# A change to a kernel

A Trainium2 kernel in raw Bass. Each change is traced through the code before it is run; then its result is given, and at the end why.

## The inputs

From the reference program:

~~~python
kernel_name = 'mk_sandwich_d1_jaxref_r4_9dda8c'
~~~

The reference program's inputs, by name, type and shape:

~~~text
L0_attn_x: float32 [1, 4096, 256]
L0_attn_ln1_g: float32 [256]
L0_attn_ln1_b: float32 [256]
L0_attn_ln2_g: float32 [256]
L0_attn_ln2_b: float32 [256]
L0_attn_att_mix_k: float32 [1, 1, 256]
L0_attn_att_mix_v: float32 [1, 1, 256]
L0_attn_att_mix_r: float32 [1, 1, 256]
L0_attn_time_decay: float32 [256]
L0_attn_time_first: float32 [256]
L0_attn_Wk: float32 [256, 256]
L0_attn_Wv: float32 [256, 256]
L0_attn_Wr: float32 [256, 256]
L0_attn_Wo: float32 [256, 256]
L0_attn_ffn_mix_k: float32 [1, 1, 256]
L0_attn_ffn_mix_r: float32 [1, 1, 256]
L0_attn_Wk_ffn: float32 [1024, 256]
L0_attn_Wr_ffn: float32 [256, 256]
L0_attn_Wv_ffn: float32 [256, 1024]
L0_ffn_w1s: float32 [256, 1024]
L0_ffn_w2s: float32 [256, 1024]
L0_ffn_w3s: float32 [1024, 256]
L0_ffn_W1: float32 [8, 256, 1024]
L0_ffn_W2: float32 [8, 256, 1024]
L0_ffn_W3: float32 [8, 1024, 256]
L0_ffn_Wg: float32 [256, 8]
~~~

## The kernel

This version passes the check below. Parts that the changes do not touch are left out, as marked.

~~~python
from contextlib import ExitStack
import concourse.bass as bass
from concourse import mybir
F32 = mybir.dt.float32
F16 = mybir.dt.float16
I32 = mybir.dt.int32
U32 = mybir.dt.uint32
ALU = mybir.AluOpType
ACT = mybir.ActivationFunctionType
AX = mybir.AxisListType
P = 128
T = 4096
C = 256
CT = C // P
F = 1024
FT = F // P
E = 8
CH = 256
TT = CH // P
NC = T // CH
NS = (T + E * (P - 1)) // P
# ... lines 22 to 28 stand in the diff
KS = 64.0
# ... lines 30 to 36 stand in the diff
def build(nc, a):
    ctx = ExitStack()
    with ctx:
        def sb(name, shape, dt=F32):
            return ctx.enter_context(nc.sbuf_tensor(name, [P] + list(shape), dt))
# ... lines 42 to 44 left out
        def S(name):
            if name not in sems:
                sems[name] = ctx.enter_context(nc.semaphore(name))
            return sems[name]
# ... lines 49 to 52 left out
        w_fv = sb("w_fv", [2, FT, C], F16)
        w_gate = sb("w_gate", [2, CT, E], F16)
        arena = sb("arena", [16 * PIECE], F16)
        raw = [arena[:, b * 2 * PIECE:(b + 1) * 2 * PIECE].bitcast(F32) for b in range(3)]
        cut = [arena[:, b * 2 * PIECE:(b + 1) * 2 * PIECE].rearrange("p (h n) -> p h n", h=2) for b in (3, 4)]
        shared_w = arena[:, 10 * PIECE:].rearrange("p (m h n) -> p m h n", m=3, h=2)
# ... lines 59 to 69 stand in the diff
        below = sb("below", [P], F16)
        ones = sb("ones", [P], F16)
        tok = [TT, C]
# ... lines 73 to 80 stand in the diff
        delta = sb("delta", chan)
        delta2 = sb("delta2", chan)
# ... lines 83 to 94 stand in the diff
        rw_s = sb("rw_s", [2] + chan, F16)
        x2 = sb("x2", tok)
        gate_r = sb("gate_r", tok)
        relu_k = [sb(f"relu_k{b}", chan) for b in range(2)]
        zero_row = ex.rearrange("p n k c -> p (n k c)")[:, 0:ROW]
        mixed2 = relu_k
        kf_s = sb("kf_s", [2, FT, CH], F16)
# ... lines 102 to 108 stand in the diff
        logit = sb("logit", [TT, E])
# ... lines 110 to 124 left out
        zero_at = sb("zero_at", [E], I32)
# ... lines 126 to 141 stand in the diff
        yp = [ps(f"yp{b}", tok) for b in range(2)]
        x_tok = a["x"].rearrange("o (c t p) d -> (o c) p t d", c=NC, p=P)
        out_rows = a["out"].rearrange("o t d -> (o t) d")
        def tiles(w):
# ... lines 146 to 164 left out
        def own_pieces(when, i, part=0):
            return range(*when.get((i, part), (0, 0))) if isinstance(i, int) else ()
        def early_piece(i, p, h):
            return [(h - 1, 0 if p == 0 else 2)] if not isinstance(i, int) or 0 <= h - 1 < E else []
        def late_piece(i, p, h):
            return [(h - 1, 1)] if p == 0 and (not isinstance(i, int) or 0 <= h - 1 < E) else []
        def own_in_raw(b, until=N_OWN):
            return OWN_BUFFER[:until].count(b)
        def on(c):
            return not isinstance(c, int) or 0 <= c < NC
# ... lines 175 to 193 left out
                step(j, j % 2, j // 2)
# ... lines 195 to 201 stand in the diff
                src, k, width, _ = pieces[n]
                b = OWN_BUFFER[n]
                if b in OWN_BUFFER[:n]:
                    sp.wait_ge(S("piece_lo"), max(o for o in range(n) if OWN_BUFFER[o] == b) + 1)
# ... lines 206 to 220 left out
            def zeros_behind_tokens():
# ... lines 222 to 224 left out
                for e in range(E):
                    at = sp.value_load(zero_at[0:1, e:e + 1], min_val=0, max_val=E * REGION - n * P)
                    sp.dma_start(routed_rows[bass.ds(at, n * P)].rearrange("(n p) d -> p n d", p=P),
                                 zero_row.unsqueeze(1).broadcast_to([P, n, ROW])).then_inc(S("zeroed"), 16)
            def step(i, p, h):
# ... lines 230 to 236 stand in the diff
                    sp.dma_start(x_in[:], x_tok[bass.ds(i + 2, 1)]).then_inc(S("x_in"), 16)
                for e, m in early_piece(i + 1, 1 - p, h + p) + late_piece(i + 1, 1 - p, h + p):
# ... lines 239 to 250 left out
        def _(pe):
            def transposes(bank, src, done):
                for t in range(TT):
                    for k in range(CT):
                        m = pe.transpose(bank[:, k, t * P:(t + 1) * P], src[:, t, k * P:(k + 1) * P], ident[:])
                m.then_inc(S(done), 1)
            def channel_major(bank, weights, x, done):
                for j in range(2):
                    for k in range(CT):
# ... lines 260 to 268 stand in the diff
            pe.wait_ge(S("ident"), 2)
            def step(i, p, h):
                c0, c1, c2 = i, i - 1, i - 2
                def projection(m):
                    name = ("k", "v", "r")[m]
# ... lines 274 to 295 stand in the diff
                def ranks():
# ... lines 297 to 324 left out
                if on(c2):
# ... lines 326 to 328 left out
                    for t in range(TT):
                        for k in range(CT):
                            m = three(pe, tp[0][:, 0, t * E:(t + 1) * E],
# ... lines 332 to 339 stand in the diff
                    if at_step(i, 1):
# ... lines 341 to 345 left out
                        channel_mix_up(q)
# ... lines 347 to 362 stand in the diff
                    wait(pe, S("rw_lo"), c0 + 1)
                    wait(pe, S("sig"), c0)
                    token_major(yp[0], rw_s, lambda s, k: small["o"][:, s, k, :], CT, "wo_mm")
# ... lines 366 to 374 stand in the diff
                    wait(pe, S(f"slot_x_in{1 - b}"), 16 * (h + b + 1))
# ... lines 376 to 404 left out
        def _(act):
# ... lines 406 to 412 left out
            def expert_hi(e, m):
# ... lines 414 to 418 left out
                elif m == 1:
# ... lines 420 to 430 stand in the diff
                wait(act, S(halo), c)
                for k in range(CT):
                    act.activation(dst[:, k, 1:CH + 1], bank[:, k, :], ACT.Identity, bias=vec[:, b, k:k + 1],
                                   scale=vec[:, g, k:k + 1]).then_inc(S(done), 1)
            for n in own_pieces(OWN_HI, -2):
# ... lines 436 to 496 stand in the diff
                    mix2_hi(c1)
# ... lines 498 to 525 stand in the diff
                        wait(act, S(("k", "v", "r")[m] + "_mm"), i + 1)
                        act.activation(mix_s[m][:, 0], mixed[m][:], ACT.Copy).then_inc(S("mix_hi"), 1)
# ... lines 528 to 549 left out
            def load_weights(n, b, part, used, value):
                e = expert_of(n)
                fresh = None
                if not isinstance(n, int) or n >= 2:
                    fresh = e != expert_of(n - 2)
                wait(act, S(used), value)
                if part == 2:
                    dst, src = expert_w[b][:, 2], w_split[bass.ds(e, 1), :, 2]
                else:
                    def half(w):
                        return w.rearrange("p m h (k n) -> p (m h k) n", k=CT)[:, :, part * F // 2:(part + 1) * F // 2]
                    dst = half(expert_w[b][:, 0:2])
                    src = half(w_split[bass.ds(e, 1), :, 0:2].rearrange("e p m h n -> (e p) m h n"))
                act.dma_start(dst, src, cond=fresh).then_inc(S(f"slot_w{part}_{b}"), 16)
            def load_x(n, b):
                act.dma_start(slot_x[b], routed_rows[rows_of(n), XF:XF + C]).then_inc(S(f"slot_x_in{b}"), 16)
            def first_slots():
                act.wait_ge(S("slot_table"), 2)
# ... lines 568 to 581 stand in the diff
                    wait(act, S("slot_t"), j + 2)
                    act.activation(slot_xs[1 - b][:, 0], tp[1 - b][:, :, 0:P], ACT.Copy).then_inc(S("slot_x_hi"), 1)
# ... lines 584 to 606 left out
        def _(dve):
            def held(sem, value):
                wait(dve, sem, value)
                if not isinstance(value, int):
# ... lines 611 to 616 stand in the diff
                dve.scalar_tensor_tensor(out=dst[:, 1, :], in0=own_raw[OWN_BUFFER[n]][:, 0:k * width],
                                         scalar=WS, in1=dst[:, 0, :], op0=ALU.mult,
                                         op1=ALU.subtract).then_inc(S("piece_lo"), 1)
            def expert_lo(e, m):
                wait(dve, S("expert_hi"), 3 * e + m + 1)
                dve.scalar_tensor_tensor(out=cut[m % 2][:, 1, :], in0=raw[m], scalar=WS, in1=cut[m % 2][:, 0, :],
                                         op0=ALU.mult, op1=ALU.subtract).then_inc(S(f"expert_lo{m}"), 1)
# ... lines 624 to 629 left out
            def normalized(dst, src, n, factor, done):
                for t in range(TT):
                    dve.tensor_scalar(dst[:, t, :], src[:, t, :], mv[n][:, t, 0:1], inv[n][:, factor, t:t + 1],
                                      ALU.subtract, ALU.mult).then_inc(S(done), 1)
            def ln0_moments(c):
                wait(dve, S("x_in"), 16 * (c + 1))
# ... lines 636 to 644 stand in the diff
                dve.tensor_copy(buf[b][:, :, 0:1], buf[1 - b][:, :, last:last + 1]).then_inc(S(done), 1)
# ... lines 646 to 662 left out
            def mix2_lo(c):
                for m in (1, 0):
                    wait(dve, S("mix2_hi"), 2 * c + 2 - m)
# ... lines 666 to 687 stand in the diff
                dve.tensor_tensor(dist[:], ex[:, E_KEEP], val[:], ALU.mult).then_inc(S("kept"), 1)
                for k in range(CT):
                    dve.tensor_tensor_scan(out=bb[:, k, 1:CH + 1], data0=ex[:, E_DECAY, k, :],
                                           data1=ex[:, E_KEEP, k, :], initial=bb[:, k, 0:1], op0=ALU.mult,
                                           op1=ALU.add).then_inc(S("bb"), 1)
            def recurrence_a(c):
                wait(dve, S("kept"), c + 1)
                for k in range(CT):
                    dve.tensor_tensor_scan(out=aa[:, k, 1:CH + 1], data0=ex[:, E_DECAY, k, :],
                                           data1=dist[:, k, :], initial=aa[:, k, 0:1], op0=ALU.mult,
                                           op1=ALU.add).then_inc(S("aa"), 1)
            def recurrence_den(c):
                wait(dve, S("bb"), CT * (c + 1))
                dve.tensor_tensor(den[:], ex[:, E_OLD], bb[:, :, 0:CH], ALU.mult).then_inc(S("denominator"), 1)
                wait(dve, S("denominator"), 4 * c + 1)
                dve.tensor_tensor(den[:], den[:], ex[:, E_NOW], ALU.add).then_inc(S("denominator"), 1)
                wait(dve, S("denominator"), 4 * c + 2)
                wait(dve, S("er"), c + 1)
                dve.scalar_tensor_tensor(out=er[:], in0=er[:], scalar=1.0, in1=den[:], op0=ALU.add,
# ... lines 707 to 709 left out
            def recurrence_num(c):
# ... lines 711 to 717 left out
                dve.tensor_tensor(val[:], val[:], er[:], ALU.mult).then_inc(S("rw"), 1)
            def rw_lo(c):
                wait(dve, S("rw_hi"), c + 1)
# ... lines 721 to 729 stand in the diff
                wait(dve, S("t2_mm"), c)
                normalized(normed2, x2, 1, 1, "normed2")
            def x3_moments(c):
                wait(dve, S("sig"), c + 1)
                wait(dve, S("fv_mm"), c + 1)
# ... lines 735 to 753 stand in the diff
                                      ALU.add).then_inc(S("ids"), 1)
# ... lines 755 to 797 left out
# ... lines 798 to 818 stand in the diff
                if on(c1):
                    halo(xn2T, c1, 1 - p, "halo2", "xn2T")
# ... lines 821 to 828 stand in the diff
# ... lines 829 to 833 left out
                for n in own_pieces(OWN_LO, i, 0):
# ... lines 835 to 848 stand in the diff
                if at_step(i, NC):
                    zeros_after()
                if at_step(i, NC + 1):
# ... lines 852 to 856 left out
                if on(c0):
# ... lines 858 to 884 stand in the diff
# ... lines 885 to 903 left out
            SLOTS, ENDS, GAP, TOKENS = range(4)
# ... lines 905 to 953 left out
            def slot_step(j, b, h):
                if is_slot(j - 2):
# ... lines 956 to 958 left out
# ... lines 959 to 966 stand in the diff
                    wait(dve, S("slot_x_hi"), j + 2)
                    dve.tensor_tensor(slot_xs[1 - b][:, 1], tp[1 - b][:, :, 0:P], slot_xs[1 - b][:, 0],
                                      ALU.subtract).then_inc(S("slot_x_lo"), 1)
# ... lines 970 to 988 left out
        def _(pool):
            def held(sem, value):
                wait(pool, sem, value)
                if not isinstance(value, int):
                    pool.tensor_tensor(hold_pool[:], eps[:, 0:1], eps[:, 1:2], ALU.add)
            pool.memset(ident[:], 0.0).then_inc(S("ident"), 1)
# ... lines 995 to 1008 stand in the diff
                    return
                pool.tensor_tensor(v[:, 1, :], v[:, 0, :], neg_half[:], ALU.pow).then_inc(s, 1)
                wait(pool, s, k + 2)
                pool.tensor_tensor(v[:, 2, :], v[:, 1, :], v[:, 1, :], ALU.mult).then_inc(s, 1)
# ... lines 1013 to 1029 stand in the diff
            pool.iota(region_row[:], [[0, TT], [REGION, E]], base=0, channel_multiplier=0,
# ... lines 1031 to 1042 left out
                               pattern=[[1, P]], channel_multiplier=-1).then_inc(S("triangle"), 1)
# ... lines 1044 to 1052 stand in the diff
                    pool.tensor_tensor(mix_s[m][:, 1], mixed[m][:], mix_s[m][:, 0],
                                       ALU.subtract).then_inc(S("mix_lo"), 1)
# ... lines 1055 to 1100 stand in the diff
                            out=routed_rows.rearrange("r (n d) -> (r n) d", n=3),
                            out_offset=bass.IndirectOffsetOnAxis(ap=part_of[:, part, t:t + 1], axis=0),
                            in_=rows[p][:, t, part * PART:(part + 1) * PART], in_offset=None).then_inc(S(done), 16)
# ... lines 1104 to 1168 left out
~~~

## The check

Each version is built for the chip and then run in the instruction-level simulator with its race detector on. The run must end, and the outputs must be finite and agree with the reference within bounds. A version can fail by a data race, a semaphore race, a deadlock, NaN or inf, wrong values, a read of memory that it has not written, or a refusal by the build. The simulator fills memory that was never written with NaN and refuses most reads of bytes that still belong to an earlier tile. The race detector takes semaphore waits and drains, with what follows from them, as order. Queue order serves between TensorE's matmuls and transposes, except in the row-tile case below; on another engine it does not order a compute instruction's write after an earlier compute instruction's read, whatever the distance. It also counts as data races, when nothing orders them, two engines on one PSUM bank and 32-partition quadrant, reads included; two matmuls from different row tiles of one tiling mode into one bank and quadrant; and two Pool instructions in which different Q7 cores both read or both write the same 16 partitions, the cores being counted from each operand's start partition. A wait on an engine's compute instruction covers its earlier compute instructions. Most reads of SBUF or PSUM bytes last written under another tensor's name are refused, padding included.

## Change 1, to the kernel above

~~~diff
--- before.py
+++ after.py
@@ -22,7 +22,7 @@
 REGION = T + CH + P
 PART = C + 4
 ROW = 3 * PART
-XF, SHARED, X1, ID = 0, PART, PART + C, PART + 2 * C
+XF, SHARED, X1, ID, OFF = 0, PART, PART + C, PART + 2 * C, PART + 2 * C + 1
 NO_TOKEN = 2 * T
 EPS = 1e-5
 WS = 64.0
@@ -30,7 +30,8 @@
 HS = 64.0
 PIECE = CT * F
 BIG = -1e38
-GUS = 4
+GUS = 2
+PAIRS = FT // 2
 def wait(eng, sem, value):
     if not isinstance(value, int) or value > 0:
         eng.wait_ge(sem, value)
@@ -59,11 +60,13 @@
         expert_w = [arena[:, b * 6 * PIECE:(b + 1) * 6 * PIECE].rearrange("p (m h n) -> p m h n", m=3, h=2)
                     for b in range(2)]
         ident = sb("ident", [P])
-        G1, B1, G2, B2, MK, MV, MR, FK, FR, TIME_DECAY, TIME_FIRST, DECAY, COLUMNS = range(13)
+        G1, B1, G2, B2, MK, MV, MR, FK, FR, TIME_DECAY, TIME_FIRST, DECAY, MINUS_FIRST, MINUS_DECAY, COLUMNS = range(15)
         vec = sb("vec", [COLUMNS, CT])
         neg_decay = sb("neg_decay", [CT, CH])
         neg_half = sb("neg_half", [TT])
         eps = sb("eps", [TT])
+        eps_ws = sb("eps_ws", [TT])
+        ws = sb("ws", [TT])
         iota_e = sb("iota_e", [E])
         iota_s = sb("iota_s", [NS, E])
         region_row = sb("region_row", [TT, E])
@@ -73,8 +76,8 @@
         chan = [CT, CH]
         x_in = sb("x_in", tok)
         x_res = sb("x_res", tok)
-        xa = [sb(f"xa{b}", tok) for b in range(2)]
-        normed = sb("normed", tok)
+        normed = [sb(f"normed{b}", tok) for b in range(2)]
+        spread = [sb(f"spread{b}", [TT]) for b in range(2)]
         normed2 = sb("normed2", tok)
         xnT = [sb(f"xnT{b}", [CT, CH + 1]) for b in range(2)]
         xn2T = [sb(f"xn2T{b}", [CT, CH + 1]) for b in range(2)]
@@ -83,12 +86,10 @@
         mixed = [sb(f"mixed{m}", chan) for m in range(3)]
         mix_s = [sb(f"mix_s{m}", [2] + chan, F16) for m in range(3)]
         mix2_s = [sb(f"mix2_s{m}", [2] + chan, F16) for m in range(2)]
-        key = sb("key", chan)
         val = sb("val", chan)
         er = sb("er", chan)
-        top = sb("top", [CT, CH + 1])
-        aa = sb("aa", [CT, CH + 1])
-        bb = sb("bb", [CT, CH + 1])
+        state = sb("state", [3, CT, CH + 1])
+        top, aa, bb = (state[:, n] for n in range(3))
         dist = sb("dist", chan)
         den, now = mixed[0:2]
         ex = sb("ex", [4, CT, CH])
@@ -102,7 +103,7 @@
         sh_s = sb("sh_s", [2, FT, CH], F16)
         rows = [sb(f"rows{b}", [TT, ROW]) for b in range(2)]
         xf_s = sb("xf_s", [2] + chan, F16)
-        gu = [sb(f"gu{b}", [CH]) for b in range(GUS)]
+        gu = [sb(f"gu{b}", [2, CH]) for b in range(GUS)]
         stats = [sb(f"stats{n}", [TT, 6]) for n in range(4)]
         mv = [sb(f"mv{n}", [TT, 2]) for n in range(4)]
         inv = [sb(f"inv{n}", [6, TT]) for n in range(4)]
@@ -126,16 +127,16 @@
         ones_row = sb("ones_row", [E])
         slot_f = sb("slot_f", [3, NS])
         behind, skipped = (b.rearrange("p k n -> p (k n)")[:, 0:NS * E].rearrange("p (s e) -> p s e", e=E)
-                           for b in (key, val))
+                           for b in (er, val))
         slot_expert = sb("slot_expert", [NS], I32)
         slot_row = sb("slot_row", [NS], I32)
-        slot_x = [normed[:, 0, :], normed2[:, 0, :]]
+        slot_x = [normed[0][:, 0, :], normed2[:, 0, :]]
         slot_rest = [rows[b][:, 1, SHARED:] for b in range(2)]
         slot_xs = [mix_s[b][:, :, :, 0:P] for b in range(2)]
         slot_g = [ex[:, b].rearrange("p k n -> p (k n)") for b in range(2)]
         slot_h = [kf_s[:, :, :, b * P:(b + 1) * P] for b in range(2)]
-        slot_sum = [xa[b][:, 0, :] for b in range(2)]
-        slot_out = [xa[b][:, 1, :] for b in range(2)]
+        slot_sum = [normed[1][:, b, :] for b in range(2)]
+        slot_out = [normed[0][:, 1, :], normed2[:, 1, :]]
         slot_id = [row_of[b][:, 0:1] for b in range(2)]
         tp = [ps(f"tp{b}", [CT, CH]) for b in range(2)]
         up = [ps(f"up{b}", [2, CH]) for b in range(4)]
@@ -195,7 +196,7 @@
         def is_slot(j):
             return not isinstance(j, int) or 0 <= j < NS
         block = ctx.enter_context(nc.Block())
-        E_NOW, E_KEEP, E_OLD, E_DECAY = range(4)
+        E_KEEP, E_DECAY, E_NOW, E_OLD = range(4)
         @block.sync
         def _(sp):
             def load_own(n):
@@ -230,7 +231,7 @@
                 for n in own_pieces(OWN_LOADS, i):
                     load_own(n)
                 if on(i - 1):
-                    wait(sp, S("x1"), i - 1)
+                    wait(sp, S("x1"), TT * (i - 1))
                     sp.dma_start(x_res[:], x_tok[bass.ds(i - 1, 1)]).then_inc(S("x_res"), 16)
                 if on(i + 2):
                     wait(sp, S("normed"), TT * (i + 2))
@@ -260,9 +261,11 @@
                         m = three(pe, bank[:, j, :], lambda s: weights(j, s, k), lambda s: x[:, s, k, :],
                                   k == 0, k == CT - 1)
                 m.then_inc(S(done), 1)
-            def token_major(bank, x, w, tiles, done):
+            def token_major(bank, x, w, tiles, done, ready=None):
                 for t in range(TT):
                     for k in range(tiles):
+                        if ready and t == 0 and k % 2 == 0:
+                            ready(k // 2)
                         m = three(pe, bank[:, t, :], lambda s: x[:, s, k, t * P:(t + 1) * P],
                                   lambda s: w(s, k), k == 0, k == tiles - 1)
                 m.then_inc(S(done), 1)
@@ -274,22 +277,27 @@
                     w = small[name]
                     wait(pe, S("mix_lo"), 3 * c0 + m + 1)
                     channel_major(up[m], lambda j, s, k: w[:, s, k, j * P:(j + 1) * P], mix_s[m], name + "_mm")
-                def shared_up(f):
-                    if f > 3:
+                def shared_up(g):
+                    gate_bank, up_bank = up[(3 + 2 * g) % 4], up[(4 + 2 * g) % 4]
+                    def of(mat):
+                        return lambda j, s, k: shared_w[:, mat, s, k * F + (2 * g + j) * P:k * F + (2 * g + j + 1) * P]
+                    if g >= 2:
                         if on(c1):
-                            wait(pe, S("relu"), 4 * c1 + f - 3)
+                            wait(pe, S("relu"), 4 * c1 + 2 * g - 2)
                         else:
-                            wait(pe, S("gu"), FT * c2 + f - 3)
-                    elif f and on(c0):
-                        wait(pe, S(("key", "val", "er")[f - 1]), c0 + 1)
-                    channel_major(up[(3 + f) % 4],
-                                  lambda m, s, k: shared_w[:, m, s, k * F + f * P:k * F + (f + 1) * P],
-                                  xf_s, "sh_up_mm")
+                            wait(pe, S("gu"), PAIRS * c2 + g - 1)
+                    elif g == 1 and on(c0):
+                        wait(pe, S("val"), c0 + 1)
+                        wait(pe, S("er"), c0 + 1)
+                    channel_major(gate_bank, of(0), xf_s, "sh_gate_mm")
+                    if g == 0 and on(c0):
+                        wait(pe, S("dist"), c0 + 1)
+                    channel_major(up_bank, of(1), xf_s, "sh_up_mm")
                 def channel_mix_up(q):
                     if on(c2):
-                        wait(pe, S("gu"), FT * c2 + q + 1)
+                        wait(pe, S(("gelu", "gu")[q % 2]), PAIRS * c2 + q // 2 + 1)
                     elif q and on(c0):
-                        wait(pe, S(("key", "val", "er")[q - 1]), c0 + 1)
+                        wait(pe, S(("dist", "val", "er")[q - 1]), c0 + 1)
                     channel_major(up[(3 + q) % 4],
                                   lambda j, s, k: w_fk[:, s, k, (2 * q + j) * P:(2 * q + j + 1) * P],
                                   mix2_s[0], "fk_mm")
@@ -332,8 +340,8 @@
                                       lambda s: xf_s[:, s, k, t * P:(t + 1) * P],
                                       lambda s: w_gate[:, s, k, :], k == 0, k == CT - 1)
                     m.then_inc(S("gate_mm"), 1)
-                    for f in range(4):
-                        shared_up(f)
+                    shared_up(0)
+                    shared_up(1)
                     if not on(c1):
                         ranks()
                 if on(c1):
@@ -347,16 +355,16 @@
                 if on(i + 1):
                     wait(pe, S("normed"), TT * (i + 2))
                     wait(pe, S("xn2T"), CT * c0)
-                    transposes(tp[1], normed, "t0_mm")
+                    transposes(tp[1], normed[1 - p], "t0_mm")
                 if on(c2):
                     if on(c1):
                         ranks()
-                    for f in range(4, FT):
-                        shared_up(f)
-                if on(c1):
-                    wait(pe, S("kf_lo"), 4 * (c1 + 1))
+                    shared_up(2)
+                    shared_up(3)
+                if on(c1):
                     wait(pe, S("y_sh"), c1 - 1)
-                    token_major(yp[1], kf_s, lambda s, k: w_fv[:, s, k, :], FT, "fv_mm")
+                    token_major(yp[1], kf_s, lambda s, k: w_fv[:, s, k, :], FT, "fv_mm",
+                                lambda q: wait(pe, S("kf_lo"), 4 * c1 + q + 1))
                 if on(c0):
                     if at_step(i, 0):
                         pe.wait_ge(S("piece_lo"), NEEDS_ATT)
@@ -366,9 +374,9 @@
                 if on(c2):
                     if at_step(i, 2):
                         pe.wait_ge(S("piece_lo"), N_OWN)
-                    wait(pe, S("sh_lo"), FT * (c2 + 1))
                     wait(pe, S("x3a"), c1 + 1 if on(c1) else NC)
-                    token_major(yp[1], sh_s, lambda s, k: shared_w[:, 2, s, k * C:(k + 1) * C], FT, "sh_dn_mm")
+                    token_major(yp[1], sh_s, lambda s, k: shared_w[:, 2, s, k * C:(k + 1) * C], FT, "sh_dn_mm",
+                                lambda g: wait(pe, S("sh_lo"), PAIRS * c2 + g + 1))
             chunk_steps(pe, step)
             def slot_step(j, b, h):
                 if is_slot(j + 1):
@@ -420,11 +428,7 @@
                     wait(act, S("expert_out1"), 16 * e)
                 else:
                     wait(act, S("expert_out0"), 16 * (e + 1))
-                if m != 1:
-                    act.activation(raw[m], raw[m], ACT.Copy, scale=WS).then_inc(S("scaled"), 1)
-                    wait(act, S("scaled"), 2 * e + 1 + m // 2)
-                act.activation(cut[m % 2][:, 0, :], raw[m], ACT.Copy,
-                               scale=WS if m == 1 else 1.0).then_inc(S("expert_hi"), 1)
+                act.activation(cut[m % 2][:, 0, :], raw[m], ACT.Copy, scale=WS).then_inc(S("expert_hi"), 1)
             def channel_norm(dst, bank, g, b, c, mm, done, mixes, n_mix, halo):
                 wait(act, S(mm), c + 1)
                 wait(act, S(mixes), n_mix * CT * (c - 1))
@@ -436,61 +440,63 @@
                 own_hi(n)
             act.wait_ge(S("vec_in"), 16)
             act.activation(vec[:, DECAY, :], vec[:, TIME_DECAY, :], ACT.Exp).then_inc(S("decay"), 1)
-            act.wait_ge(S("const"), 2)
+            act.activation(vec[:, MINUS_FIRST, :], vec[:, TIME_FIRST, :], ACT.Copy, scale=-1.0).then_inc(S("minus"), 1)
+            act.wait_ge(S("decay"), 1)
+            act.activation(vec[:, MINUS_DECAY, :], vec[:, DECAY, :], ACT.Copy, scale=-1.0).then_inc(S("minus"), 1)
+            act.wait_ge(S("minus"), 2)
+            act.wait_ge(S("const"), 4)
             act.wait_ge(S("state0"), 6)
             def step(i, p, h):
                 c0, c1, c2 = i, i - 1, i - 2
-                def sh_hi(f):
-                    wait(act, S("gu"), FT * c2 + f + 1)
+                def sh_hi(g):
+                    wait(act, S("gu"), PAIRS * c2 + g + 1)
                     wait(act, S("sh_dn_mm"), c2)
-                    act.activation(sh_s[:, 0, f, :], gu[f % GUS][:], ACT.Copy).then_inc(S("sh_hi"), 1)
-                def gelu(f):
-                    wait(act, S("sh_up_mm"), FT * c2 + f + 1)
-                    wait(act, S("sh_lo"), FT * c2 + f + 1 - GUS)
-                    act.activation(gu[f % GUS][:], up[(3 + f) % 4][:, 0, :], ACT.Gelu,
+                    act.activation(sh_s[:, 0, 2 * g:2 * g + 2, :], gu[g % GUS][:], ACT.Copy).then_inc(S("sh_hi"), 1)
+                def gelu(g):
+                    wait(act, S("sh_gate_mm"), PAIRS * c2 + g + 1)
+                    wait(act, S("sh_lo"), PAIRS * c2 + g + 1 - GUS)
+                    act.activation(gu[g % GUS][:], up[(3 + 2 * g) % 4][:], ACT.Gelu,
                                    scale=1 / WS).then_inc(S("gelu"), 1)
-                def kf(q):
+                def relu_up(q):
+                    n = 4 * c1 + q
+                    wait(act, S("fk_mm"), n + 1)
+                    wait(act, S("kf_lo"), n - 1)
+                    act.activation(relu_k[q % 2][:], up[(11 + q) % 4][:], ACT.Relu,
+                                   scale=KS ** 0.5 / WS).then_inc(S("relu"), 1)
+                def kf_square(q):
                     n = 4 * c1 + q
                     r = relu_k[q % 2]
-                    wait(act, S("fk_mm"), n + 1)
-                    wait(act, S("kf_lo"), n - 1)
-                    act.activation(r[:], up[(11 + q) % 4][:], ACT.Relu, scale=KS ** 0.5 / WS).then_inc(S("relu"), 1)
                     wait(act, S("relu"), n + 1)
                     act.activation(r[:], r[:], ACT.Square).then_inc(S("kf"), 1)
+                def kf_hi(q):
+                    n = 4 * c1 + q
                     wait(act, S("kf"), n + 1)
                     wait(act, S("fv_mm"), c1)
-                    act.activation(kf_s[:, 0, 2 * q:2 * q + 2, :], r[:], ACT.Copy).then_inc(S("kf_hi"), 1)
-                def gelus(first, last, highs):
-                    for f in range(first, last):
-                        gelu(f)
-                        if first < f <= first + highs:
-                            sh_hi(f - 1)
+                    act.activation(kf_s[:, 0, 2 * q:2 * q + 2, :], relu_k[q % 2][:], ACT.Copy).then_inc(S("kf_hi"), 1)
                 for n in own_pieces(OWN_HI, i, 0):
                     own_hi(n)
                 if on(c0):
                     wait(act, S("rw_lo"), c0)
-                    wait(act, S("k_mm"), c0 + 1)
-                    act.activation(key[:], up[0][:], ACT.Copy, scale=1 / WS).then_inc(S("key"), 1)
                     wait(act, S("v_mm"), c0 + 1)
                     act.activation(val[:], up[1][:], ACT.Copy, scale=1 / WS).then_inc(S("val"), 1)
                 if on(c1):
                     channel_norm(xn2T[1 - p], tp[1], G2, B2, c1, "t2_mm", "xn2T", "mix2", 2, "halo2")
                 if on(c2):
                     wait(act, S("t4_mm"), c2 + 1)
-                    wait(act, S("sh_up_mm"), FT * c2)
+                    wait(act, S("sh_up_mm"), PAIRS * c2)
                     act.activation(xf_s[:, 0], tp[0][:], ACT.Copy).then_inc(S("xf_hi"), 1)
                 if on(c0):
                     wait(act, S("r_mm"), c0 + 1)
                     act.activation(er[:], up[2][:], ACT.Exp, scale=-1 / WS).then_inc(S("er"), 1)
                     wait(act, S("dist"), c0 + 1)
-                    for n, v in ((E_OLD, TIME_FIRST), (E_DECAY, DECAY)):
+                    for n, v, sign in ((E_KEEP, MINUS_DECAY, -1), (E_DECAY, DECAY, 1), (E_NOW, MINUS_FIRST, -1),
+                                       (E_OLD, TIME_FIRST, 1)):
                         for k in range(CT):
-                            act.activation(ex[:, n, k, :], dist[:, k, :], ACT.Relu,
-                                           bias=vec[:, v, k:k + 1]).then_inc(S("above"), 1)
-                    wait(act, S("below0"), 4 * (c0 + 1))
-                    act.activation(ex[:, 0:2], ex[:, 0:2], ACT.Exp).then_inc(S("exps"), 1)
-                    wait(act, S("above"), 4 * (c0 + 1))
-                    act.activation(ex[:, 2:4], ex[:, 2:4], ACT.Exp, scale=-1.0).then_inc(S("exps"), 1)
+                            act.activation(ex[:, n, k, :], dist[:, k, :], ACT.Relu, bias=vec[:, v, k:k + 1],
+                                           scale=sign / WS).then_inc(S("above"), 1)
+                    for n in (0, 2):
+                        wait(act, S("above"), 8 * c0 + 2 * n + 4)
+                        act.activation(ex[:, n:n + 2], ex[:, n:n + 2], ACT.Exp, scale=-1.0).then_inc(S("exps"), 1)
                 for e, m in late_piece(i, p, h):
                     expert_hi(e, m)
                 if on(c1):
@@ -498,28 +504,42 @@
                 for n in own_pieces(OWN_HI, i, 1):
                     own_hi(n)
                 if on(c2):
-                    gelus(0, 4, 2)
-                if on(c1):
-                    kf(0)
-                if on(c2):
-                    sh_hi(2)
-                    sh_hi(3)
-                if on(c1):
-                    for q in range(1, 4):
-                        kf(q)
+                    gelu(0)
+                    gelu(1)
+                if on(c1):
+                    relu_up(0)
+                if on(c2):
+                    sh_hi(0)
+                if on(c1):
+                    kf_square(0)
+                    relu_up(1)
+                    kf_hi(0)
+                    kf_square(1)
+                if on(c2):
+                    sh_hi(1)
+                if on(c1):
+                    kf_hi(1)
+                    relu_up(2)
+                    kf_square(2)
+                    relu_up(3)
+                    kf_hi(2)
+                    kf_square(3)
+                    kf_hi(3)
                 if on(i + 1):
                     channel_norm(xnT[1 - p], tp[1], G1, B1, i + 1, "t0_mm", "xnT", "mix", 3, "halo")
                 if on(c1):
                     wait(act, S("r2_mm"), c1 + 1)
-                    wait(act, S("x3n"), TT * c1)
+                    wait(act, S("x1"), TT * c1)
                     act.activation(gate_r[:], yp[0][:], ACT.Tanh, scale=0.5 / WS).then_inc(S("sig"), 1)
                 if on(c0):
                     wait(act, S("rw"), c0 + 1)
                     wait(act, S("wo_mm"), c0)
                     act.activation(rw_s[:, 0], val[:], ACT.Copy).then_inc(S("rw_hi"), 1)
                 if on(c2):
-                    gelus(4, FT, 4)
-                    sh_hi(FT - 1)
+                    gelu(2)
+                    gelu(3)
+                    sh_hi(2)
+                    sh_hi(3)
                 if on(i + 1):
                     for m in range(3):
                         wait(act, S("mix"), CT * (3 * (i + 1) + m + 1))
@@ -568,14 +588,14 @@
                 for m in range(3):
                     act.wait_ge(S(f"expert_out{m}"), 16 * E)
                 for part in range(2):
-                    load_weights(0, 0, part, "sh_up_mm", FT * NC)
+                    load_weights(0, 0, part, "sh_up_mm", PAIRS * NC)
                 act.wait_ge(S("scattered_xf"), 16 * TT)
                 act.wait_ge(S("scattered0"), 16 * TT * (NC // 2))
                 act.wait_ge(S("scattered1"), 16 * TT * (NC // 2 - 1))
                 for n in range(2):
                     load_x(n, n)
                 for part in range(2):
-                    load_weights(1, 1, part, "sh_up_mm", FT * NC)
+                    load_weights(1, 1, part, "sh_up_mm", PAIRS * NC)
             chunk_steps(act, step)
             def slot_step(j, b, h):
                 if is_slot(j + 1):
@@ -611,6 +631,8 @@
                     dve.memset(hold_dve[:], 0.0)
             dve.memset(neg_half[:], -0.5).then_inc(S("const"), 1)
             dve.memset(eps[:], EPS).then_inc(S("const"), 1)
+            dve.memset(eps_ws[:], EPS * WS * WS).then_inc(S("const"), 1)
+            dve.memset(ws[:], WS).then_inc(S("const"), 1)
             def own_lo(n):
                 _, k, width, dst = pieces[n]
                 dve.wait_ge(S("piece_hi"), n + 1)
@@ -636,9 +658,8 @@
                 moments(0, x_in, c)
             def ln0(c, b):
                 wait(dve, S("inv0"), c + 1)
-                normalized(xa[b], x_in, 0, 1, "xa")
-                wait(dve, S("t0_mm"), c)
-                normalized(normed, x_in, 0, 5, "normed")
+                wait(dve, S("t0_mm"), c - 1)
+                normalized(normed[b], x_in, 0, 5, "normed")
             def halo(buf, c, b, done, norm):
                 wait(dve, S(norm), CT * (c + 1))
                 last = 0 if isinstance(c, int) and c == 0 else CH
@@ -666,22 +687,15 @@
                     dve.tensor_tensor(mix2_s[m][:, 1], mixed2[m][:], mix2_s[m][:, 0],
                                       ALU.subtract).then_inc(S("mix2_lo"), 1)
             def carry_and_top(c):
-                for st in (top, aa, bb):
-                    dve.tensor_copy(st[:, :, 0:1], st[:, :, CH:CH + 1]).then_inc(S("carry"), 1)
-                wait(dve, S("key"), c + 1)
-                wait(dve, S("carry"), 3 * (c + 1))
+                dve.tensor_copy(state[:, :, :, 0:1], state[:, :, :, CH:CH + 1]).then_inc(S("carry"), 1)
+                wait(dve, S("k_mm"), c + 1)
+                wait(dve, S("carry"), c + 1)
                 for k in range(CT):
-                    dve.tensor_tensor_scan(out=top[:, k, 1:CH + 1], data0=neg_decay[:, k, :], data1=key[:, k, :],
+                    dve.tensor_tensor_scan(out=top[:, k, 1:CH + 1], data0=neg_decay[:, k, :], data1=up[0][:, k, :],
                                            initial=top[:, k, 0:1], op0=ALU.add, op1=ALU.max).then_inc(S("top"), 1)
             def distances(c):
                 wait(dve, S("top"), CT * (c + 1))
-                dve.tensor_tensor(dist[:], key[:], top[:, :, 0:CH], ALU.subtract).then_inc(S("dist"), 1)
-            def held_below_zero(c):
-                wait(dve, S("dist"), c + 1)
-                for n, v in ((E_NOW, TIME_FIRST), (E_KEEP, DECAY)):
-                    for k in range(CT):
-                        dve.tensor_scalar(ex[:, n, k, :], dist[:, k, :], vec[:, v, k:k + 1], 0.0,
-                                          ALU.add, ALU.min).then_inc(S("below0"), 1)
+                dve.tensor_tensor(dist[:], up[0][:], top[:, :, 0:CH], ALU.subtract).then_inc(S("dist"), 1)
             def recurrence_b(c):
                 wait(dve, S("exps"), 2 * (c + 1))
                 wait(dve, S("val"), c + 1)
@@ -721,9 +735,11 @@
                 dve.tensor_tensor(rw_s[:, 1], val[:], rw_s[:, 0], ALU.subtract).then_inc(S("rw_lo"), 1)
             def x2_moments(c, b):
                 wait(dve, S("wo_mm"), c + 1)
-                dve.scalar_tensor_tensor(out=x2[:], in0=yp[0][:], scalar=1 / WS, in1=xa[b][:], op0=ALU.mult,
-                                         op1=ALU.add).then_inc(S("x2"), 1)
-                wait(dve, S("x2"), c + 1)
+                wait(dve, S("spread"), c + 1)
+                for t in range(TT):
+                    dve.scalar_tensor_tensor(out=x2[:, t, :], in0=normed[b][:, t, :], scalar=spread[b][:, t:t + 1],
+                                             in1=yp[0][:, t, :], op0=ALU.mult, op1=ALU.add).then_inc(S("x2"), 1)
+                wait(dve, S("x2"), TT * (c + 1))
                 moments(1, x2, c)
             def ln2(c):
                 wait(dve, S("inv1"), c + 1)
@@ -735,19 +751,21 @@
                 dve.scalar_tensor_tensor(out=gate_r[:], in0=gate_r[:], scalar=1.0, in1=yp[1][:],
                                          op0=ALU.add, op1=ALU.mult).then_inc(S("x3a"), 1)
                 wait(dve, S("x3a"), c + 1)
-                dve.scalar_tensor_tensor(out=gate_r[:], in0=gate_r[:], scalar=0.5 / (WS * KS), in1=x2[:],
+                dve.scalar_tensor_tensor(out=gate_r[:], in0=gate_r[:], scalar=0.5 / KS, in1=x2[:],
                                          op0=ALU.mult, op1=ALU.add).then_inc(S("x3"), 1)
                 wait(dve, S("x3"), c + 1)
                 moments(2, gate_r, c)
             def x1_moments(c, b, h):
                 wait(dve, S("inv2"), c + 1)
-                normalized(gate_r, gate_r, 2, 1, "x3n")
-                wait(dve, S("x3n"), TT * (c + 1))
                 wait(dve, S("x_res"), 16 * (c + 1))
                 wait(dve, S(f"scattered{b}"), 16 * TT * h)
                 x1 = rows[b][:, :, X1:X1 + C]
-                dve.tensor_tensor(x1, gate_r[:], x_res[:], ALU.add).then_inc(S("x1"), 1)
-                wait(dve, S("x1"), c + 1)
+                for t in range(TT):
+                    dve.scalar_tensor_tensor(out=x1[:, t, :], in0=gate_r[:, t, :], scalar=inv[2][:, 1, t:t + 1],
+                                             in1=x_res[:, t, :], op0=ALU.mult, op1=ALU.add).then_inc(S("x1"), 1)
+                dve.tensor_tensor(rows[b][:, :, OFF:OFF + 1], mv[2][:, :, 0:1], inv[2][:, 1, :].unsqueeze(2),
+                                  ALU.mult).then_inc(S("off"), 1)
+                wait(dve, S("x1"), TT * (c + 1))
                 moments(3, x1, c)
                 if not isinstance(c, int) or c >= 2:
                     dve.tensor_scalar(rows[b][:, :, ID:ID + 1], rows[b][:, :, ID:ID + 1], float(2 * CH), None,
@@ -798,21 +816,21 @@
             dve.wait_ge(S("decay"), 1)
             dve.wait_ge(S("state0"), 6)
             for k in range(CT):
-                dve.tensor_scalar(neg_decay[:, k, :], neg_decay[:, k, :], vec[:, DECAY, k:k + 1], None,
-                                  ALU.subtract).then_inc(S("neg_decay"), 1)
+                dve.tensor_scalar(neg_decay[:, k, :], neg_decay[:, k, :], vec[:, DECAY, k:k + 1], WS,
+                                  ALU.subtract, ALU.mult).then_inc(S("neg_decay"), 1)
             dve.wait_ge(S("iotas"), 4)
             dve.wait_ge(S("neg_decay"), CT)
             dve.tensor_copy(next_row[:], region_row[:]).then_inc(S("first_rows"), 1)
             dve.wait_ge(S("first_rows"), 1)
             def step(i, p, h):
                 c0, c1, c2 = i, i - 1, i - 2
-                def shared(*fs):
+                def shared(g):
                     if on(c2):
-                        for f in fs:
-                            wait(dve, S("gelu"), FT * c2 + f + 1)
-                            dve.scalar_tensor_tensor(out=gu[f % GUS][:], in0=up[(3 + f) % 4][:, 1, :],
-                                                     scalar=HS / WS, in1=gu[f % GUS][:], op0=ALU.mult,
-                                                     op1=ALU.mult).then_inc(S("gu"), 1)
+                        wait(dve, S("gelu"), PAIRS * c2 + g + 1)
+                        wait(dve, S("sh_up_mm"), PAIRS * c2 + g + 1)
+                        dve.scalar_tensor_tensor(out=gu[g % GUS][:], in0=up[(4 + 2 * g) % 4][:], scalar=HS / WS,
+                                                 in1=gu[g % GUS][:], op0=ALU.mult,
+                                                 op1=ALU.mult).then_inc(S("gu"), 1)
                 if on(c0):
                     carry_and_top(c0)
                     distances(c0)
@@ -821,8 +839,6 @@
                 if on(c2):
                     wait(dve, S("xf_hi"), c2 + 1)
                     dve.tensor_tensor(xf_s[:, 1], tp[0][:], xf_s[:, 0], ALU.subtract).then_inc(S("xf_lo"), 1)
-                if on(c0):
-                    held_below_zero(c0)
                 if on(i + 1) and not at_step(i, -1):
                     ln0_moments(i + 1)
                 if on(c1):
@@ -835,14 +851,12 @@
                     own_lo(n)
                 if on(i + 1) and not at_step(i, -1):
                     ln0(i + 1, 1 - p)
-                shared(0, 1)
+                shared(0)
                 if on(c0):
                     recurrence_b(c0)
-                shared(2)
+                shared(1)
                 if on(c0):
                     recurrence_a(c0)
-                shared(3)
-                if on(c0):
                     recurrence_den(c0)
                 if on(c2):
                     placing(c2, p, h - 1)
@@ -858,27 +872,28 @@
                     recurrence_num(c0)
                 if on(i + 1):
                     halo(xnT, i + 1, 1 - p, "halo", "xnT")
+                for e, m in early_piece(i, p, h) if p == 0 else ():
+                    expert_lo(e, m)
                 if on(c0):
                     rw_lo(c0)
                 if at_step(i, NC + 1):
-                    shared(4)
+                    shared(2)
                     slots_of_experts()
-                    shared(5)
+                    shared(3)
                     places_of_slots()
-                    shared(6, 7)
                     last_slots()
                 else:
-                    shared(4, 5)
+                    shared(2)
                     if on(i + 1):
                         mix0(i + 1, 1 - p)
-                    shared(6, 7)
+                    shared(3)
                 for n in own_pieces(OWN_LO, i, 1):
                     own_lo(n)
                 if on(c1):
                     x3_moments(c1)
                 if on(c0):
                     x2_moments(c0, p)
-                for e, m in late_piece(i, p, h):
+                for e, m in late_piece(i, p, h) if p == 0 else early_piece(i, p, h):
                     expert_lo(e, m)
                 if on(c1):
                     x1_moments(c1, 1 - p, h + p - 1)
@@ -959,8 +974,10 @@
                     dve.tensor_scalar(slot_sum[b], slot_sum[b], mv[b][:, 0, 0:1], inv[b][:, 1, 0:1],
                                       ALU.subtract, ALU.mult).then_inc(S("slot_norm"), 1)
                     wait(dve, S("slot_norm"), n + 1)
-                    dve.tensor_tensor(slot_out[b], slot_sum[b], slot_rest[b][:, X1 - SHARED:X1 - SHARED + C],
-                                      ALU.add).then_inc(S("slot_out"), 1)
+                    dve.scalar_tensor_tensor(out=slot_out[b], in0=slot_sum[b],
+                                             scalar=slot_rest[b][:, OFF - SHARED:OFF - SHARED + 1],
+                                             in1=slot_rest[b][:, X1 - SHARED:X1 - SHARED + C], op0=ALU.subtract,
+                                             op1=ALU.add).then_inc(S("slot_out"), 1)
                     dve.tensor_scalar(slot_id[b], slot_rest[b][:, ID - SHARED:ID - SHARED + 1], float(NO_TOKEN), None,
                                       ALU.add).then_inc(S("slot_done"), 1)
                 if is_slot(j + 1):
@@ -995,14 +1012,15 @@
             pool.wait_ge(S("ident"), 1)
             pool.affine_select(out=ident[:], in_=ident[:], compare_op=ALU.not_equal, fill=1.0, base=0,
                                pattern=[[-1, P]], channel_multiplier=1).then_inc(S("ident"), 1)
-            pool.wait_ge(S("const"), 2)
-            def inverse(n, c, twice=False):
+            pool.wait_ge(S("const"), 4)
+            def inverse(n, c, floor, b=None):
                 v = inv[n]
                 s = S(f"inv{n}_s")
-                k = (6 if twice else 1) * c
+                twice = b is not None
+                k = (7 if twice else 1) * c
                 wait(pool, S(f"mv{n}"), TT * (c + 1))
                 done = S(f"inv{n}")
-                pool.tensor_tensor(v[:, 0, :], mv[n][:, :, 1], eps[:], ALU.add).then_inc(s, 1)
+                pool.tensor_tensor(v[:, 0, :], mv[n][:, :, 1], floor[:], ALU.add).then_inc(s, 1)
                 wait(pool, s, k + 1)
                 if not twice:
                     pool.tensor_tensor(v[:, 1, :], v[:, 0, :], neg_half[:], ALU.pow).then_inc(done, 1)
@@ -1013,17 +1031,21 @@
                 wait(pool, s, k + 3)
                 pool.tensor_tensor(v[:, 3, :], v[:, 2, :], mv[n][:, :, 1], ALU.mult).then_inc(s, 1)
                 wait(pool, s, k + 4)
-                pool.tensor_tensor(v[:, 2, :], v[:, 3, :], eps[:], ALU.add).then_inc(s, 1)
+                pool.tensor_tensor(v[:, 2, :], v[:, 3, :], floor[:], ALU.add).then_inc(s, 1)
                 wait(pool, s, k + 5)
                 pool.tensor_tensor(v[:, 4, :], v[:, 2, :], neg_half[:], ALU.pow).then_inc(s, 1)
                 wait(pool, s, k + 6)
                 pool.tensor_tensor(v[:, 5, :], v[:, 4, :], v[:, 1, :], ALU.mult).then_inc(done, 1)
+                pool.tensor_tensor(v[:, 3, :], v[:, 2, :], v[:, 4, :], ALU.mult).then_inc(s, 1)
+                wait(pool, s, k + 7)
+                wait(pool, S("x2"), TT * (c - 1))
+                pool.tensor_tensor(spread[b][:], v[:, 3, :], ws[:], ALU.mult).then_inc(S("spread"), 1)
             def difference(out, x, c, halo_done, mixes, n_mix, norm, done):
                 wait(pool, S(halo_done), c + 1)
                 wait(pool, S(norm), CT * (c + 1))
                 wait(pool, S(mixes), CT * n_mix * c)
                 pool.tensor_tensor(out[:], x[:, :, 1:CH + 1], x[:, :, 0:CH], ALU.subtract).then_inc(S(done), 1)
-            inverse(0, 0, True)
+            inverse(0, 0, eps, 0)
             small_ints = dict(allow_small_or_imprecise_dtypes=True)
             pool.iota(iota_e[:], [[1, E]], base=0, channel_multiplier=0, **small_ints).then_inc(S("iotas"), 1)
             pool.iota(iota_s[:], [[1, NS], [0, E]], base=0, channel_multiplier=0, **small_ints).then_inc(S("iotas"), 1)
@@ -1044,9 +1066,9 @@
             pool.wait_ge(S("rows0"), 4)
             def step(i, p, h):
                 c0, c1, c2 = i, i - 1, i - 2
-                def sh_lo(f):
-                    wait(pool, S("sh_hi"), FT * c2 + f + 1)
-                    pool.tensor_tensor(sh_s[:, 1, f, :], gu[f % GUS][:], sh_s[:, 0, f, :],
+                def sh_lo(g):
+                    wait(pool, S("sh_hi"), PAIRS * c2 + g + 1)
+                    pool.tensor_tensor(sh_s[:, 1, 2 * g:2 * g + 2, :], gu[g % GUS][:], sh_s[:, 0, 2 * g:2 * g + 2, :],
                                        ALU.subtract).then_inc(S("sh_lo"), 1)
                 def mix_lo(m):
                     wait(pool, S("mix_hi"), 3 * (i + 1) + m + 1)
@@ -1055,46 +1077,40 @@
                 if on(c1):
                     difference(delta2, xn2T[1 - p], c1, "halo2", "mix2", 2, "xn2T", "delta2")
                 if on(i + 1) and not at_step(i, -1):
-                    inverse(0, i + 1, True)
+                    inverse(0, i + 1, eps, 1 - p)
                 if on(c0):
                     wait(pool, S("exps"), 2 * c0 + 1)
                     wait(pool, S("val"), c0 + 1)
                     pool.tensor_tensor(now[:], ex[:, E_NOW], val[:], ALU.mult).then_inc(S("now"), 1)
-                for e, m in early_piece(i, p, h):
-                    wait(pool, S("expert_hi"), 3 * e + m + 1)
-                    pool.tensor_tensor(cut[m % 2][:, 1, :], raw[m], cut[m % 2][:, 0, :],
-                                       ALU.subtract).then_inc(S(f"expert_lo{m}"), 1)
                 def kf_lo(q):
                     wait(pool, S("kf_hi"), 4 * c1 + q + 1)
                     pool.tensor_tensor(kf_s[:, 1, 2 * q:2 * q + 2, :], relu_k[q % 2][:],
                                        kf_s[:, 0, 2 * q:2 * q + 2, :], ALU.subtract).then_inc(S("kf_lo"), 1)
                 if on(c2):
                     sh_lo(0)
+                if on(c1):
+                    kf_lo(0)
+                if on(c2):
                     sh_lo(1)
-                if on(c1):
-                    kf_lo(0)
-                if on(c2):
-                    sh_lo(2)
-                    sh_lo(3)
                 if on(c1):
                     for q in range(1, 4):
                         kf_lo(q)
                 if on(i + 1):
                     difference(delta, xnT[1 - p], i + 1, "halo", "mix", 3, "xnT", "delta")
                 if on(c2):
-                    for f in range(4, FT):
-                        sh_lo(f)
+                    sh_lo(2)
+                    sh_lo(3)
                 if on(i + 1):
                     mix_lo(0)
                     mix_lo(1)
                 if on(c1):
-                    inverse(2, c1)
-                if on(c0):
-                    inverse(1, c0)
+                    inverse(2, c1, eps_ws)
+                if on(c0):
+                    inverse(1, c0, eps_ws)
                 if on(i + 1):
                     mix_lo(2)
                 if on(c1):
-                    inverse(3, c1)
+                    inverse(3, c1, eps)
                 def scatter_part(part, done):
                     for t in range(TT):
                         pool.indirect_dma_start(
~~~

### Trace

1. Hunks in order.
- Constants: OFF = 773, GUS = 2, PAIRS = 4.
- SBUF: vec gains MINUS_FIRST and MINUS_DECAY. eps_ws and ws are new. xa is replaced by two normed tensors and two spread tensors. key goes, and top/aa/bb become slices of state. gu doubles in width.
- Slot aliases: behind moves onto er; slot_sum and slot_out move onto normed and normed2.
- Index order: `E_KEEP, E_DECAY, E_NOW, E_OLD = range(4)` replaces `E_NOW, E_KEEP, E_OLD, E_DECAY`.
- SP: the x1 count becomes TT per chunk.
- PE: shared_up runs on pairs with separate gate and up banks; token_major takes per-pair waits.
- ACT: no key copy, four relu pairs and two exps, split relu/square/hi, expert_hi in one pass.
- DVE: scans read up[0], below0 is gone, x2 is scaled by WS, the x1 mean goes to OFF, expert_lo takes the early pieces.
- Pool: inverse takes floor and b, spread is produced, expert lo is removed.

2. OFF and rows. ROW = 3*260 = 780, X1 = 516..771, ID = 772, OFF = 773, so OFF lies inside the row. In slot_rest its index is 773-260 = 513 of 520. x1 now holds gate_r*inv + x_res without the mean term, and OFF = mean*inv. LN3 is unchanged by a shift per token, and slot_out subtracts OFF. The operands of the OFF product are all [P, TT, 1]. The scatter's wait stands in left-out lines, so that side stays unsettled.

3. Scaling. spread = WS*v2*v2^-0.5 = WS*sqrt(v2), and normed = (x-mean)*v1*v4, so normed*spread is WS times the old xa. yp[0] carries WS already. eps_ws = EPS*WS² fits LN2 and the x3 norm, and 0.5/KS fits the WS-scaled x3. The values agree.

4. inverse counts. With twice, s is raised for v0, v1, v2, v3, v2, v4 and v3: seven, equal to k = 7*c. spread[b] is rewritten for chunk c after `wait(pool, S("x2"), TT * (c - 1))`, which covers its reader, chunk c-2. The const waits become 4 against four memsets. These hold.

5. PSUM banks. Pairs use g=0: (3,0), g=1: (1,2), g=2: (3,0), g=3: (1,2). Is up[0] overwritten while DVE still reads k? `wait(pe, S("dist"), c0 + 1)` precedes the up matmuls of g=0. channel_mix q=0 on bank 3 waits gelu 1, q=1 on bank 0 waits gu 1, q=2 on bank 1 waits gelu 2, q=3 on bank 2 waits gu 2. Then g=2 waits relu 4*c1+2 and g=3 waits 4*c1+4. Bank 3 of the next chunk follows sh_dn, which waited for all four sh_lo. Each bank has been read before it is refilled.

6. ACT order. relu_up(2) waits kf_lo 4c1+1, which needs kf_hi(0), issued before it. relu_up(3) waits 4c1+2, which needs kf_hi(1), also before. gelu(2) waits sh_lo PAIRS*c2+1, and sh_hi(0) is earlier. No cycle appears here.

7. Expert cutting. hi = raw*WS in fp16 and lo = raw*WS - hi on DVE, the same numbers as before. DVE takes m=0 and m=1 when p=0, and m=2 when p=1, so each is cut once and the expert_lo counters keep their totals. The early call in ACT stands in left-out lines.

8. The decay exponentials. dist is now scaled by WS. For KEEP and NOW, Relu(-dist/WS - v) followed by Exp with scale -1 gives exp(min(z,0)); for DECAY and OLD it gives exp(-relu(z)). The MINUS columns are written by ACT and waited on through minus 2. `above` rises by 8 per chunk; the wait is 8*c0+4 before the first exp and 8*c0+8 before the second. The values are right.

9. Who reads each half of ex? The loop `for n in (0, 2)` does `act.activation(ex[:, n:n + 2], ...).then_inc(S("exps"), 1)`. The first exp covers indices 0 and 1, now E_KEEP and E_DECAY. The second covers 2 and 3, now E_NOW and E_OLD.
- Before the change the first exp covered 0 and 1 as E_NOW and E_KEEP.
- DVE's recurrence_b waits `exps` 2*(c+1), which covers both halves.
- Pool, in context lines that did not change, does `wait(pool, S("exps"), 2 * c0 + 1)`, then the val wait, then `pool.tensor_tensor(now[:], ex[:, E_NOW], val[:], ALU.mult)`.

At chunk 0 Pool passes at exps >= 1, when only indices 0 and 1 are exponentiated. It then reads index 2, which the second ACT instruction rewrites in place. At chunk 7 the wait is 15 while index 2 is complete at 16. At chunk 15 it is 31 against 32.

10. Does anything else order that read after the second exp? The val wait names an ACT copy issued before the exps. Earlier in the Pool step, delta2 waits on halo2, xn2T and mix2, and inverse(0) waits on mv0 and on x2 of an older chunk. None of these follows from the second exp of chunk c0. Queue order in ACT gives Pool nothing, since the two engines meet only through semaphores. Even the relu writes of E_NOW may be unfinished, because the first exp waits only for above 8*c0+4. So the read of E_NOW and the ACT writes of it are unordered on every chunk. If Pool reads early it takes a relu value in place of an exponential, and `now` would also be wrong.

11. Remaining places. slot_sum on normed[1] is used after the last x2. behind on er follows the last recurrence_num on the same engine, a chunk earlier. state's carry copy reads column CH and writes column 0, which are disjoint. The x_res and gate_r waits on x1 use TT*(i-1) and TT*c1, matching two increments per chunk.

12. Weighing. The reordering moved E_NOW into the second exponential, while Pool's wait still counts one. This is met in the first chunk and does not rest on unseen lines. Wrong values would follow from the same access, but the detector should name the unordered pair first: ACT's write of ex[:, 2] against Pool's read. The forecast is a data race.

Verdict before the run: it fails with a data race (chance of passing: 4 in 100).

### Result

The version failed with a data race.

~~~text
RaceCondition: Single-core race (core 0)
READ(ex) without proper synchronization with prior op WRITE(ex) which is Activation instruction #28, but this READ is only synchronized with Activation instructions through #27.
Prior Instruction I-4601 : ACT Activation wait:S[above]>=8 out=[dt.float32@ex_set+1024:[[2048, 128], [1, 1024]]] in=[dt.float32@ex_set+1024:[[2048, 128], [1, 1024]], 0, -1, 0] func=ActivationFunctionType.Exp  update:S[exps]++1
Current Instruction I-8562 :  PL TensorTensor wait:S[val]>=1 out=[dt.float32@mixed1_set:[[512, 128], [1, 512]]] in=[dt.float32@ex_set+1024:[[2048, 128], [1, 512]], dt.float32@val_set:[[512, 128], [1, 512]]] op=AluOpType.mult  update:S[now]++1
~~~

## Trying a fix

Steps 9 and 10 found this. READ(ex) is Pool's I-8562 at ex_set+1024, E_NOW; the prior WRITE is ACT's second exp, I-4601, Activation #28, where Pool is ordered only through #27. Pool must wait for exps 2*c0+2, which keeps the new index order.

~~~diff
--- before.py
+++ after.py
@@ -1080,5 +1080,5 @@
                     inverse(0, i + 1, eps, 1 - p)
                 if on(c0):
-                    wait(pool, S("exps"), 2 * c0 + 1)
+                    wait(pool, S("exps"), 2 * c0 + 2)
                     wait(pool, S("val"), c0 + 1)
                     pool.tensor_tensor(now[:], ex[:, E_NOW], val[:], ALU.mult).then_inc(S("now"), 1)
~~~

The count 2*c0+2 is reached only at the second exp of chunk c0, so the read of E_NOW follows its final write. That exp needs only above 8*c0+8, raised by earlier ACT relus, and nothing from now, so no cycle arises. The sole other use of exps already waits for both halves. The remaining risk is a second fault hidden by this early stop, in the moved expert pieces, the slot aliases or a left-out wait. Chance of passing: 85 in 100.

The patched version passed the check.

The pass confirms that Pool's wait on `exps` was one count short, and that no second fault in the change stops this check; the patched version was not run on a chip. The patch cures the fault and adds no order beyond the second Exp, at the price of the overlap of `now` with it. "The sole other use of exps" holds for printed lines only and is a guess at the left-out ones.

## Why change 1 failed

The rule, from the check, is that semaphore waits and drains, with what follows from them, order two engines. Before the change the wait for one Exp was enough, because `E_NOW` lay in the first Exp's half. A chip could be harmed too: the Trainium skill's architecture page calls unsynchronised access to the same memory a real hazard, and Pool could multiply `val` by a Relu value not yet exponentiated.

The trace in hindsight. Step 9 decided it: the moved index against the unchanged count, with 1 against 2, 15 against 16 and 31 against 32, all right.

Step 10 is false in "Even the relu writes of E_NOW may be unfinished, because the first exp waits only for above 8*c0+4". All eight Relus are issued before the first Exp, and by the check a wait on a compute instruction covers the earlier compute instructions on its engine. The message agrees: Activation through #27 is ordered, so only the second Exp is open. For the same reason step 10 goes too far in "Queue order in ACT gives Pool nothing" and in calling "the ACT writes of it" unordered: of those writes of chunk c0 only the second Exp's is.

Step 11's remark on `behind` and `slot_sum`, and step 2's on the scatter, rest on left-out lines; the patched version's pass shows no fault there under the check. Step 11's "a chunk earlier" does not match the printed lines: `recurrence_num` last runs at chunk 15, and `slots_of_experts()` stands under `at_step(i, NC + 1)`, 17, two steps later.

To carry over. When a change renumbers the slices of a buffer that one engine finishes in several signalled parts, recompute for each reader on another engine which increment now completes its slice, including readers whose lines the diff leaves alone.
